# A change to a kernel

A Trainium2 kernel in Tile. Each change is traced through the code before it is run; then its result is given, and at the end why.

## The inputs

The reference program's inputs, by name, type and shape:

~~~text
L0_attn_hidden_states: float32 [2, 512, 512]
L0_attn_Wq: float32 [512, 4096]
L0_attn_bq: float32 [4096]
L0_attn_Wk: float32 [512, 4096]
L0_attn_bk: float32 [4096]
L0_attn_Wv: float32 [512, 4096]
L0_attn_bv: float32 [4096]
L0_attn_Wo: float32 [4096, 512]
L0_attn_bo: float32 [512]
L0_attn_gq: float32 [4096]
L0_attn_gk: float32 [4096]
L0_ffn_W_base: float32 [512, 512]
L0_ffn_b_base: float32 [512]
L0_ffn_W_gate: float32 [8, 512]
L0_ffn_W_thr: float32 [1, 512]
L0_ffn_b_thr: float32 [1]
L0_ffn_A: float32 [8, 16, 512]
L0_ffn_B: float32 [8, 512, 16]
~~~

## The kernel

This version passes the check below.

~~~python
from contextlib import ExitStack
import concourse.bass as bass
import concourse.tile as tile
from concourse import mybir
from concourse.bass import ts
from concourse.bass_isa import ReduceOp
from concourse.masks import make_identity
from concourse._compat import with_exitstack
F32 = mybir.dt.float32
AF = mybir.ActivationFunctionType
ALU = mybir.AluOpType
AX = mybir.AxisListType
P = 128
S = 512
D = 512
H = 32
INNER = H * P
NT = S // P
NK = D // P
GH = 4
E, R = 8, 16
ET = mybir.EngineType
IN_ORDER = {ET.PE, ET.DVE, ET.Activation, ET.Pool}
LN_EPS = 1e-5
RMS_EPS = 1e-6
@with_exitstack
def kernel_body(ctx: ExitStack, tc: tile.TileContext, x, wq, wk, wv, wo, vecs, rows, wbase, gates, bexp, out):
    nc = tc.nc
    B = x.shape[0]
    N = H * B
    const = ctx.enter_context(tc.tile_pool(name="const", bufs=1))
    xpool = ctx.enter_context(tc.tile_pool(name="xpool", bufs=B * NT))
    npool = ctx.enter_context(tc.tile_pool(name="npool", bufs=B * NK))
    vpool = ctx.enter_context(tc.tile_pool(name="vpool", bufs=2 * B * NT))
    qpool = ctx.enter_context(tc.tile_pool(name="qpool", bufs=5))
    kpool = ctx.enter_context(tc.tile_pool(name="kpool", bufs=5))
    opool = ctx.enter_context(tc.tile_pool(name="opool", bufs=GH * B + 10))
    spool = ctx.enter_context(tc.tile_pool(name="spool", bufs=3))
    tmp = ctx.enter_context(tc.tile_pool(name="tmp", bufs=6))
    wpool = ctx.enter_context(tc.tile_pool(name="wpool", bufs=4))
    small = ctx.enter_context(tc.tile_pool(name="small", bufs=4))
    psum = ctx.enter_context(tc.tile_pool(name="psum", bufs=4, space=bass.MemoryType.PSUM))
    dram = ctx.enter_context(tc.tile_pool(name="dram", bufs=1, space=bass.MemoryType.DRAM))
    def tt(name):
        return tmp.tile([P, 512], F32, tag="tmp", name=name)
    def wide(name):
        return spool.tile([P, NT, 512], F32, tag="wide", name=name)
    turn_of = [0]
    def pt(name, tag=None):
        if tag is None:
            tag = ("ps", "aux")[turn_of[0] % 2]
            turn_of[0] += 1
        return psum.tile([P, 512], F32, tag=tag, name=name)
    def load_x(b, t, name):
        xt = xpool.tile([P, D], F32, tag="x", name=f"{name}{b}_{t}")
        nc.sync.dma_start(out=xt, in_=x[b, ts(t, P), :])
        return xt
    def load_w(src, name):
        w = wpool.tile([P, 4, 512], F32, tag="w", name=name)
        nc.sync.dma_start(out=w, in_=src.rearrange("(c p) f -> p c f", p=P))
        return w
    xs = [[load_x(b, t, "x") for t in range(NT)] for b in range(B)]
    wq0 = load_w(wq[:, ts(0, GH * P)], "w_q0")
    ident = const.tile([P, P], F32, tag="ident", name="ident")
    make_identity(nc, ident)
    ones = const.tile([P, P], F32, tag="ones", name="ones")
    nc.gpsimd.memset(ones, 1.0)
    epst = const.tile([P, 3], F32, tag="epst", name="epst")
    nc.gpsimd.memset(epst[:, 0:1], LN_EPS)
    nc.gpsimd.memset(epst[:, 1:2], RMS_EPS)
    nc.gpsimd.memset(epst[:, 2:3], P * RMS_EPS)
    vec = const.tile([P, 5, H], F32, tag="vec", name="vec")
    nc.sync.dma_start(out=vec, in_=vecs)
    bq, bk, bv = (vec[:, i, :] for i in range(3))
    row = const.tile([P, 2 * D + 1], F32, tag="row", name="row")
    nc.sync.dma_start(out=row, in_=rows.partition_broadcast(P))
    bo_b, bbase_b, bthr = row[:, 0:D], row[:, D : 2 * D], row[:, 2 * D : 2 * D + 1]
    nbthr = const.tile([P, 1], F32, tag="nbthr", name="nbthr")
    gate_sb = const.tile([P, NK, E * R + E + 1], F32, tag="gate", name="gate_sb")
    nc.sync.dma_start(out=gate_sb, in_=gates.rearrange("(c p) f -> p c f", p=P))
    bexp_sb = const.tile([P, D], F32, tag="bexp", name="bexp_sb")
    nc.sync.dma_start(out=bexp_sb, in_=bexp)
    def norms(srcs, name):
        waiting = []
        def ready():
            i, mv, rs = waiting.pop(0)
            nc.vector.reciprocal(rs, rs)
            shift = small.tile([P, 1], F32, tag="shift", name=f"shift_{name}_{i}")
            nc.vector.scalar_tensor_tensor(shift, mv[:, 0:1], -1.0, rs, ALU.mult, ALU.mult)
            return i, rs, shift
        for i, src in enumerate(srcs):
            st = small.tile([P, 6], F32, tag="st", name=f"st_{name}_{i}")
            mv = small.tile([P, 2], F32, tag="mv", name=f"mv_{name}_{i}")
            nc.vector.bn_stats(st, src)
            nc.vector.bn_aggr(mv, st)
            rs = small.tile([P, 1], F32, tag="rs", name=f"rs_{name}_{i}")
            nc.scalar.activation(rs, mv[:, 1:2], AF.Sqrt, bias=epst[:, 0:1], scale=1.0)
            waiting.append((i, mv, rs))
            if i > 0:
                yield ready()
        yield ready()
    def norm_transposed(tiles, name, tag):
        n = wide(f"n_{name}")
        pss = [pt(f"nt_{name}_{c}", tag) for c in range(NK)]
        for i, rs, shift in norms(tiles, name):
            nc.scalar.activation(n[:, i, :], tiles[i], AF.Identity, bias=shift, scale=rs)
            for c in range(NK):
                nc.tensor.transpose(pss[c][:, ts(i, P)], n[:, i, ts(c, P)], ident)
        outs = []
        for c in range(NK):
            o = npool.tile([P, 512], F32, tag="nT", name=f"nT_{name}_{c}")
            if c % 2 == 0:
                nc.vector.tensor_copy(o, pss[c])
            else:
                nc.scalar.copy(o, pss[c])
            outs.append(o)
        return outs
    def token_sums(xTs):
        (b11, b21), (b12, b22) = ((xT[0:2], xT[2:4]) for xT in xTs)
        first, second = wide("t12"), wide("t34")
        t1, t2, t3, t4 = first[:, 0:2], first[:, 2:4], second[:, 0:2], second[:, 2:4]
        for c in range(2):
            nc.vector.tensor_tensor(t1[:, c], b12[c], b11[c], ALU.subtract)
            nc.vector.tensor_tensor(t2[:, c], b22[c], t1[:, c], ALU.subtract)
            nc.vector.tensor_tensor(t3[:, c], b22[c], b12[c], ALU.subtract)
            nc.vector.tensor_tensor(t4[:, c], b21[c], t2[:, c], ALU.subtract)
        return [[t[:, c] for c in range(2)] for t in (t1, t2, t3, t4)]
    def weight_sums(w, name):
        a11, a12, a21, a22 = w[:, 0:2, 0:256], w[:, 2:4, 0:256], w[:, 0:2, 256:512], w[:, 2:4, 256:512]
        out = [vpool.tile([P, 2, 256], F32, tag="v", name=f"s{i + 1}_{name}") for i in range(4)]
        s1, s2, s3, s4 = out
        nc.gpsimd.tensor_tensor(s1, a21, a22, ALU.add)
        nc.gpsimd.tensor_tensor(s2, s1, a11, ALU.subtract)
        nc.gpsimd.tensor_tensor(s3, a11, a21, ALU.subtract)
        nc.gpsimd.tensor_tensor(s4, a12, s2, ALU.subtract)
        return [a11, a12, a22] + out
    def project(xTs, sums, w_src, bias, step, name, pool, keep, accs, w):
        G = H // GH
        begun = set()
        parts = weight_sums(w, f"{name}0")
        for g in range(G):
            a11, a12, a22, s1, s2, s3, s4 = parts
            if g + 1 < G:
                w = load_w(w_src[:, ts(g + 1, GH * P)], f"w_{name}{g + 1}")
                parts = weight_sums(w, f"{name}{g + 1}")
            def product(i, a, x, j):
                ps = pt(f"p{i}_{name}{g}_{j}")
                for c in range(2):
                    nc.tensor.matmul(ps, a[:, c, ts(j, P)], x[c], start=(c == 0), stop=(c == 1))
                return ps
            def column(v, j):
                return v[:, g * GH + j : g * GH + j + 1]
            def tile_of(what, j):
                return opool.tile([P, 512], F32, tag="o", name=f"{what}_{name}{g}_{j}")
            def head(b, j):
                return pool.tile([P, 512], F32, tag=name, name=f"{name}{b}_{g * GH + j}")
            def keep_it(o, b, j):
                h = g * GH + j
                nc.sync.dma_start(out=keep[b, h], in_=o)
                if b not in begun:
                    begun.add(b)
                    nc.scalar.activation(accs[b], o, AF.Square)
                else:
                    sq = tt(f"sq_{name}{b}_{h}")
                    nc.scalar.activation(sq, o, AF.Square)
                    nc.gpsimd.tensor_tensor(accs[b], accs[b], sq, ALU.add)
            two = range(2)
            u1 = [tile_of("u1", j) for j in two]
            for j in two:
                ps = product(1, a11, xTs[0][0:2], j)
                nc.scalar.activation(u1[j], ps, AF.Identity, bias=column(bias, j), scale=1.0)
            for j in two:
                ps = product(2, a12, xTs[0][2:4], j)
                o = head(0, j)
                nc.vector.tensor_tensor(o, ps, u1[j], ALU.add)
                keep_it(o, 0, j)
            if len(xTs) < B:
                xTs.append(norm_transposed(xs[1], "a1", "aux"))
                sums.extend(token_sums(xTs))
            t1, t2, t3, t4 = sums
            u2 = [tile_of("u2", j) for j in two]
            for j in two:
                ps = product(6, s2, t2, j)
                nc.vector.tensor_tensor(u2[j], ps, u1[j], ALU.add)
            u3 = [tile_of("u3", j) for j in two]
            for j in two:
                ps = product(7, s3, t3, j)
                nc.vector.scalar_tensor_tensor(u3[j], ps, column(step, j), u2[j], ALU.add, ALU.add)
            for j in two:
                ps = product(4, a22, t4, j)
                o = head(0, j + 2)
                nc.vector.tensor_tensor(o, ps, u3[j], ALU.add)
                keep_it(o, 0, j + 2)
            for j in two:
                ps = product(5, s1, t1, j)
                o = head(1, j + 2)
                nc.vector.tensor_tensor(o, ps, u3[j], ALU.add)
                nc.vector.tensor_tensor(u2[j], ps, u2[j], ALU.add)
                keep_it(o, 1, j + 2)
            for j in two:
                ps = product(3, s4, xTs[1][2:4], j)
                o = head(1, j)
                nc.vector.tensor_tensor(o, ps, u2[j], ALU.add)
                keep_it(o, 1, j)
            yield g
    def attention():
        xTs = [norm_transposed(xs[0], "a0", "aux")]
        nc.vector.tensor_scalar(nbthr, bthr, -1.0, None, ALU.mult)
        gqk = const.tile([P, H], F32, tag="gqk", name="gqk")
        nc.vector.tensor_tensor(gqk, vec[:, 3, :], vec[:, 4, :], ALU.mult)
        same = const.tile([P, 4, 32], F32, tag="same", name="same")
        for i in range(4):
            rows32 = slice(32 * i, 32 * i + 32)
            for j in range(4):
                nc.vector.tensor_copy(same[rows32, j, :], ident[rows32, rows32])
        rqs = [const.tile([P, 512], F32, tag=f"rq{b}", name=f"rq{b}") for b in range(B)]
        rks = [const.tile([P, NT], F32, tag=f"rk{b}", name=f"rk{b}") for b in range(B)]
        keptq = dram.tile([B, H, P, 512], F32, tag="q", name="keptq")
        keptk = dram.tile([B, H, P, 512], F32, tag="k", name="keptk")
        accq = [xpool.tile([P, 512], F32, tag="x", name=f"accq{b}") for b in range(B)]
        acck = [xpool.tile([P, 512], F32, tag="x", name=f"acck{b}") for b in range(B)]
        steps = const.tile([P, 2, H], F32, tag="steps", name="steps")
        for i in range(2):
            of, to = (v.rearrange("p (g j) -> p g j", j=GH) for v in (vec[:, i, :], steps[:, i, :]))
            nc.vector.tensor_tensor(to[:, :, 0:2], of[:, :, 2:4], of[:, :, 0:2], ALU.subtract)
        sums4 = []
        for _ in project(xTs, sums4, wq, bq, steps[:, 0, :], "q", qpool, keptq, accq, wq0):
            pass
        wk0 = load_w(wk[:, ts(0, GH * P)], "w_k0")
        for g in project(xTs, sums4, wk, bk, steps[:, 1, :], "k", kpool, keptk, acck, wk0):
            if g == 0:
                for b in range(B):
                    ssq = pt(f"ssq{b}")
                    nc.tensor.matmul(ssq, ones, accq[b], start=True, stop=True)
                    nc.scalar.activation(rqs[b], ssq, AF.Sqrt, bias=epst[:, 1:2], scale=1.0 / INNER)
                    nc.vector.reciprocal(rqs[b], rqs[b])
        def key_scales(b):
            ssk = pt(f"ssk{b}")
            for t in range(NT):
                nc.tensor.matmul(ssk[:, t : t + 1], acck[b][:, ts(t, P)], ones[:, 0:1], start=True, stop=True)
            nc.scalar.activation(rks[b], ssk[:, 0:NT], AF.Sqrt, bias=epst[:, 2:3], scale=float(P) / INNER)
            nc.vector.reciprocal(rks[b], rks[b])
        vs, wvs, wos = {}, {}, {}
        def load_wv(g):
            if g < H // GH:
                wvs[g] = load_w(wv[:, ts(g, GH * P)], f"wv{g}")
        def load_wo(g):
            wos[g] = load_w(wo[ts(g, GH * P), :], f"wo{g}")
        def values(g, n):
            b, t = divmod(n, NT)
            ps = pt(f"psv{b}_{g}_{t}")
            for c in range(NK):
                nc.tensor.matmul(ps, xTs[b][c][:, ts(t, P)], wvs[g][:, c, :], start=(c == 0), stop=(c == NK - 1))
            v = vpool.tile([P, 512], F32, tag="v", name=f"v{b}_{g}_{t}")
            nc.scalar.copy(v, ps)
            vs[b, g, t] = v
        qs, kk = {}, {}
        def fetch(i):
            h, b = divmod(i, B)
            k = kpool.tile([P, 512], F32, tag="k", name=f"kh{b}_{h}")
            nc.sync.dma_start(out=k, in_=keptk[b, h])
            q = qpool.tile([P, 512], F32, tag="q", name=f"qh{b}_{h}")
            nc.sync.dma_start(out=q, in_=keptq[b, h])
            qs[i], kk[i] = q, k
        def scaled(i):
            h, b = divmod(i, B)
            nc.vector.scalar_tensor_tensor(qs[i], qs[i], gqk[:, h : h + 1], rqs[b], ALU.mult, ALU.mult)
        ss, ms = {}, {}
        def scores(i):
            h, b = divmod(i, B)
            s = wide(f"s{b}_{h}")
            for k in range(NT):
                ps = pt(f"pss{b}_{h}_{k}")
                nc.tensor.matmul(ps, kk[i][:, ts(k, P)], qs[i], start=True, stop=True)
                nc.scalar.activation(s[:, k, :], ps, AF.Copy, scale=rks[b][:, k : k + 1])
            m = tt(f"m{b}_{h}")
            nc.vector.tensor_tensor(m, s[:, 0, :], s[:, 1, :], ALU.max)
            nc.vector.tensor_tensor(m, m, s[:, 2, :], ALU.max)
            nc.vector.tensor_tensor(m, m, s[:, 3, :], ALU.max)
            top = tt(f"top{b}_{h}")
            nc.gpsimd.partition_all_reduce(top, m, P, ReduceOp.max)
            ss[i], ms[i] = s, top
        def sums(i):
            s = ss[i]
            d = tt(f"d{i}")
            nc.vector.tensor_tensor(d, s[:, 0, :], s[:, 1, :], ALU.add)
            nc.vector.tensor_tensor(d, d, s[:, 2, :], ALU.add)
            nc.vector.tensor_tensor(d, d, s[:, 3, :], ALU.add)
            return d
        def turned(i, d):
            dT = tt(f"dT{i}")
            nc.vector.transpose(dT, d)
            part = small.tile([P, 16], F32, tag="part", name=f"part{i}")
            nc.vector.tensor_reduce(part, dT.rearrange("p (j r) -> p j r", r=32), AX.X, ALU.add)
            return part
        def reciprocals(i, part):
            psd = pt(f"psd{i}")
            nc.tensor.matmul(psd[:, 0:16], same.rearrange("p i c -> p (i c)"), part, start=True, stop=True)
            inv = small.tile([P, 16], F32, tag="inv", name=f"inv{i}")
            nc.vector.reciprocal(inv, psd[:, 0:16])
            r = tt(f"r{i}")
            nc.vector.transpose(
                r.rearrange("p (j c) -> p j c", c=32), inv.unsqueeze(2).to_broadcast([P, 16, 32])
            )
            return r
        def exponentials(i):
            s, top = ss[i], ms[i]
            nc.vector.tensor_tensor(s, s, top.unsqueeze(1).to_broadcast([P, NT, 512]), ALU.subtract)
            nc.scalar.activation(s, s, AF.Exp)
        os = {}
        def weighted(i):
            h, b = divmod(i, B)
            g, j = divmod(h, GH)
            po = pt(f"o{b}_{h}")
            for k in range(NT):
                nc.tensor.matmul(po, vs[b, g, k][:, ts(j, P)], ss[i][:, k, :], start=(k == 0), stop=(k == NT - 1))
            return po
        def divided(i, po, r):
            h, b = divmod(i, B)
            o = opool.tile([P, 512], F32, tag="o", name=f"oh{b}_{h}")
            nc.vector.tensor_tensor(o, po, r, ALU.mult)
            nc.scalar.activation(o, o, AF.Identity, bias=bv[:, h : h + 1], scale=1.0)
            os[b, h] = o
        ys = [xpool.tile([P, 512], F32, tag="x", name=f"y{n}") for n in range(B * NT)]
        def outward(g, n, tag=None):
            b, t = divmod(n, NT)
            ps = pt(f"psy{b}_{g}_{t}", tag)
            for j in range(GH):
                o = os[b, g * GH + j]
                nc.tensor.matmul(ps, o[:, ts(t, P)], wos[g][:, j, :], start=(j == 0), stop=(j == GH - 1))
            return lambda: nc.vector.tensor_tensor(ys[n], ps, bo_b if g == 0 else ys[n], ALU.add)
        G = GH * B
        NG = H // GH
        v_tasks = {i: [] for i in range(N)}
        for k in range(NT):
            v_tasks[k // 2].append((0, NT + k))
        for k in range(G):
            v_tasks[2 + k * 6 // G].append((1, k))
        for i in range(G, N - G):
            v_tasks[i].append((i // G + 1, i % G))
        o_tasks = {i: [] for i in range(N)}
        early = G * (NG - 2) * 7 // 8
        for k in range(G * (NG - 1)):
            i = G + k * 8 // 7 if k < early else N - G + (k - early) * G // (G * (NG - 1) - early)
            o_tasks[i].append((k // G, k % G))
        load_wv(0)
        load_wv(1)
        for i in range(3):
            fetch(i)
        for i in range(2):
            scaled(i)
        for n in range(NT):
            if n >= 2:
                key_scales(n - 2)
            values(0, n)
        scores(0)
        exponentials(0)
        for i in range(N):
            g, n = divmod(i, G)
            if i + 3 < N:
                fetch(i + 3)
            if i + 2 < N:
                scaled(i + 2)
            if n == 4:
                load_wo(g)
                load_wv(g + 2)
            d = sums(i)
            if i + 1 < N:
                scores(i + 1)
            adds = [outward(*task) for task in o_tasks[i]]
            for task in v_tasks[i]:
                values(*task)
            part = turned(i, d)
            if i + 1 < N:
                exponentials(i + 1)
            for add in adds:
                add()
            po = weighted(i)
            divided(i, po, reciprocals(i, part))
        again = [[kpool.tile([P, 512], F32, tag="k", name=f"xr{b}_{t}") for t in range(NT)] for b in range(B)]
        for b in range(B):
            for t in range(NT):
                nc.sync.dma_start(out=again[b][t], in_=x[b, ts(t, P), :])
        wb = load_w(wbase, "wb")
        adds = [outward(NG - 1, n, "ps") for n in range(NT)]
        for add in adds:
            add()
        adds = [outward(NG - 1, NT + n, "aux") for n in range(NT)]
        for b in range(B):
            x2 = ys[b * NT : (b + 1) * NT]
            for _ in residual(again[b], x2, f"r{b}"):
                pass
            if b == 0:
                first = ffn(0, x2, wb)
                next(first)
                for add in adds:
                    add()
                next(first)
            else:
                second = ffn(1, x2, wb)
                for part in (second, first, first, second, second):
                    next(part)
                for _ in first:
                    pass
                for _ in second:
                    pass
    def residual(xts, ys, name):
        waiting = []
        def add():
            i, rs = waiting.pop(0)
            nc.vector.scalar_tensor_tensor(ys[i], ys[i], rs, xts[i], ALU.mult, ALU.add)
            return i
        for i, rs, shift in norms(ys, name):
            nc.scalar.activation(xts[i], xts[i], AF.Identity, bias=shift, scale=1.0)
            if waiting:
                yield add()
            waiting.append((i, rs))
        yield add()
    def ffn(b, xs, w):
        xT = norm_transposed(xs, f"f{b}", "ps" if b == 0 else "aux")
        yield
        hs = tmp.tile([P, NT, E * R + E + 1], F32, tag="hs", name=f"hs{b}", bufs=1)
        for t in range(NT):
            ps = pt(f"hg{b}_{t}", "aux")
            for c in range(NK):
                nc.tensor.matmul(
                    ps[:, 0 : E * R + E + 1], xT[c][:, ts(t, P)], gate_sb[:, c, :], start=(c == 0), stop=(c == NK - 1)
                )
            nc.scalar.copy(hs[:, t, :], ps[:, 0 : E * R + E + 1])
        pss = []
        for t in range(NT):
            ps = pt(f"f{b}_{t}", "ps")
            for c in range(NK):
                nc.tensor.matmul(ps, xT[c][:, ts(t, P)], w[:, c, :], start=(c == 0), stop=False)
            pss.append(ps)
        yield
        def sm(name, n=NT):
            return small.tile([P, n], F32, tag=name, name=f"{name}{b}", bufs=1)
        def per_token(v):
            return v.unsqueeze(2).to_broadcast([P, NT, E])
        gl = hs[:, :, E * R : E * R + E]
        mx = sm("gmx")
        nc.vector.tensor_reduce(mx, gl, AX.X, ALU.max)
        ew = small.tile([P, NT, E], F32, tag="ew", name=f"ew{b}", bufs=1)
        nc.vector.tensor_tensor(ew, gl, per_token(mx), ALU.subtract)
        nc.scalar.activation(ew, ew, AF.Exp)
        thr = sm("thr")
        nc.scalar.activation(thr, hs[:, :, E * R + E], AF.Exp, bias=nbthr, scale=-1.0)
        nc.vector.tensor_scalar(thr, thr, 8.0, 8.0, ALU.mult, ALU.add)
        nc.vector.reciprocal(thr, thr)
        se = sm("gse")
        nc.vector.tensor_reduce(se, ew, AX.X, ALU.add)
        nc.vector.reciprocal(se, se)
        nc.vector.tensor_tensor(ew, ew, per_token(se), ALU.mult)
        nc.vector.tensor_tensor(ew, ew, per_token(thr), ALU.subtract)
        nc.vector.tensor_scalar(ew, ew, 0.0, None, ALU.max)
        ws = sm("gws")
        nc.vector.tensor_reduce(ws, ew, AX.X, ALU.add)
        iz = sm("giz")
        nc.vector.tensor_scalar(iz, ws, 0.0, None, ALU.is_equal)
        nc.vector.tensor_tensor(ws, ws, iz, ALU.add)
        nc.vector.reciprocal(ws, ws)
        nc.vector.tensor_scalar(ws, ws, 2.0, None, ALU.mult)
        nc.vector.tensor_tensor(ew, ew, per_token(ws), ALU.mult)
        pst = pt(f"hT{b}", "aux")
        for t in range(NT):
            hw = tt(f"hw{b}_{t}")
            nc.vector.tensor_tensor(
                hw[:, 0 : E * R].rearrange("p (e r) -> p e r", r=R),
                hs[:, t, 0 : E * R].rearrange("p (e r) -> p e r", r=R),
                ew[:, t, :].unsqueeze(2).to_broadcast([P, E, R]),
                ALU.mult,
            )
            nc.tensor.transpose(pst[:, ts(t, P)], hw[:, 0:P], ident)
        yield
        hT = tt(f"hwT{b}")
        nc.scalar.copy(hT, pst)
        zs = []
        for t in range(NT):
            nc.tensor.matmul(pss[t], hT[:, ts(t, P)], bexp_sb, start=False, stop=True)
            z = vpool.tile([P, 512], F32, tag="v", name=f"z{b}_{t}")
            nc.vector.tensor_tensor(z, pss[t], bbase_b, ALU.add)
            zs.append(z)
        yield
        for t in residual(xs, zs, f"z{b}"):
            nc.sync.dma_start(out=out[b, ts(t, P), :], in_=zs[t])
    with tc.manual_schedule(engines=IN_ORDER):
        attention()
def kernel(
    L0_attn_hidden_states, L0_attn_Wq, L0_attn_bq, L0_attn_Wk, L0_attn_bk, L0_attn_Wv, L0_attn_bv, L0_attn_Wo,
    L0_attn_bo, L0_attn_gq, L0_attn_gk, L0_ffn_W_base, L0_ffn_b_base, L0_ffn_W_gate, L0_ffn_W_thr, L0_ffn_b_thr,
    L0_ffn_A, L0_ffn_B,
):
    import numpy as np
    import concourse.bacc as bacc
    from concourse.bass_utils import run_bass_kernel_spmd
    head_vectors = [L0_attn_bq, L0_attn_bk, L0_attn_bv, L0_attn_gq, L0_attn_gk]
    arrays = {
        "x": L0_attn_hidden_states,
        "wq": L0_attn_Wq,
        "wk": L0_attn_Wk,
        "wv": L0_attn_Wv,
        "wo": L0_attn_Wo,
        "vecs": np.stack([np.asarray(v).reshape(H, P).T for v in head_vectors], axis=1),
        "rows": np.concatenate([np.asarray(v).reshape(-1) for v in (L0_attn_bo, L0_ffn_b_base, L0_ffn_b_thr)]),
        "wbase": np.asarray(L0_ffn_W_base).T,
        "gates": np.concatenate(
            [np.asarray(L0_ffn_A).reshape(E * R, D), np.asarray(L0_ffn_W_gate), np.asarray(L0_ffn_W_thr)], axis=0
        ).T,
        "bexp": np.asarray(L0_ffn_B).transpose(0, 2, 1).reshape(E * R, D),
    }
    arrays = {f"in_{k}": np.ascontiguousarray(v) for k, v in arrays.items()}
    shape = arrays["in_x"].shape
    nc = bacc.Bacc("TRN2", target_bir_lowering=False, num_devices=1)
    args = [nc.dram_tensor(k, v.shape, mybir.dt.from_np(v.dtype), kind="ExternalInput").ap() for k, v in arrays.items()]
    args.append(nc.dram_tensor("out", shape, F32, kind="ExternalOutput").ap())
    with tile.TileContext(nc) as tc:
        kernel_body(tc, *args)
    r = run_bass_kernel_spmd(nc, [arrays], core_ids=[0])
    return r.results[0]["out"]
~~~

## The check

Each version is built for the chip and then run in the instruction-level simulator with its race detector on. The run must end, and the outputs must be finite and agree with the reference within bounds. A version can fail by a data race, a semaphore race, a deadlock, NaN or inf, wrong values, a read of memory that it has not written, or a refusal by the build. The simulator fills memory that was never written with NaN and refuses most reads of bytes that still belong to an earlier tile. Tile gives a tile its slot at its first write; tiles of one tag take their slots in the order in which the code first writes them, while other ready work may be reordered; a deadlock over slots is found when the kernel is built.

## Change 1, to the kernel above

~~~diff
--- before.py
+++ after.py
@@ -31,7 +31,7 @@
     const = ctx.enter_context(tc.tile_pool(name="const", bufs=1))
     xpool = ctx.enter_context(tc.tile_pool(name="xpool", bufs=B * NT))
     npool = ctx.enter_context(tc.tile_pool(name="npool", bufs=B * NK))
-    vpool = ctx.enter_context(tc.tile_pool(name="vpool", bufs=2 * B * NT))
+    vpool = ctx.enter_context(tc.tile_pool(name="vpool", bufs=3 * NT))
     qpool = ctx.enter_context(tc.tile_pool(name="qpool", bufs=5))
     kpool = ctx.enter_context(tc.tile_pool(name="kpool", bufs=5))
     opool = ctx.enter_context(tc.tile_pool(name="opool", bufs=GH * B + 10))
@@ -117,14 +117,15 @@
         return outs
     def token_sums(xTs):
         (b11, b21), (b12, b22) = ((xT[0:2], xT[2:4]) for xT in xTs)
-        first, second = wide("t12"), wide("t34")
-        t1, t2, t3, t4 = first[:, 0:2], first[:, 2:4], second[:, 0:2], second[:, 2:4]
+        t1, t2, t3, t4 = (
+            [xpool.tile([P, 512], F32, tag="x", name=f"t{i + 1}_{c}") for c in range(2)] for i in range(4)
+        )
         for c in range(2):
-            nc.vector.tensor_tensor(t1[:, c], b12[c], b11[c], ALU.subtract)
-            nc.vector.tensor_tensor(t2[:, c], b22[c], t1[:, c], ALU.subtract)
-            nc.vector.tensor_tensor(t3[:, c], b22[c], b12[c], ALU.subtract)
-            nc.vector.tensor_tensor(t4[:, c], b21[c], t2[:, c], ALU.subtract)
-        return [[t[:, c] for c in range(2)] for t in (t1, t2, t3, t4)]
+            nc.vector.tensor_tensor(t1[c], b12[c], b11[c], ALU.subtract)
+            nc.vector.tensor_tensor(t2[c], b22[c], t1[c], ALU.subtract)
+            nc.vector.tensor_tensor(t3[c], b22[c], b12[c], ALU.subtract)
+            nc.vector.tensor_tensor(t4[c], b21[c], t2[c], ALU.subtract)
+        return [t1, t2, t3, t4]
     def weight_sums(w, name):
         a11, a12, a21, a22 = w[:, 0:2, 0:256], w[:, 2:4, 0:256], w[:, 0:2, 256:512], w[:, 2:4, 256:512]
         out = [vpool.tile([P, 2, 256], F32, tag="v", name=f"s{i + 1}_{name}") for i in range(4)]
@@ -134,7 +135,7 @@
         nc.gpsimd.tensor_tensor(s3, a11, a21, ALU.subtract)
         nc.gpsimd.tensor_tensor(s4, a12, s2, ALU.subtract)
         return [a11, a12, a22] + out
-    def project(xTs, sums, w_src, bias, step, name, pool, keep, accs, w):
+    def project(xTs, sums, w_src, bias, step, name, pool, keep, accs, w, gain=None):
         G = H // GH
         begun = set()
         parts = weight_sums(w, f"{name}0")
@@ -156,7 +157,6 @@
                 return pool.tile([P, 512], F32, tag=name, name=f"{name}{b}_{g * GH + j}")
             def keep_it(o, b, j):
                 h = g * GH + j
-                nc.sync.dma_start(out=keep[b, h], in_=o)
                 if b not in begun:
                     begun.add(b)
                     nc.scalar.activation(accs[b], o, AF.Square)
@@ -164,6 +164,9 @@
                     sq = tt(f"sq_{name}{b}_{h}")
                     nc.scalar.activation(sq, o, AF.Square)
                     nc.gpsimd.tensor_tensor(accs[b], accs[b], sq, ALU.add)
+                if gain is not None:
+                    nc.scalar.activation(o, o, AF.Copy, scale=gain[:, h : h + 1])
+                nc.sync.dma_start(out=keep[b, h], in_=o)
             two = range(2)
             u1 = [tile_of("u1", j) for j in two]
             for j in two:
@@ -217,14 +220,14 @@
         rks = [const.tile([P, NT], F32, tag=f"rk{b}", name=f"rk{b}") for b in range(B)]
         keptq = dram.tile([B, H, P, 512], F32, tag="q", name="keptq")
         keptk = dram.tile([B, H, P, 512], F32, tag="k", name="keptk")
-        accq = [xpool.tile([P, 512], F32, tag="x", name=f"accq{b}") for b in range(B)]
-        acck = [xpool.tile([P, 512], F32, tag="x", name=f"acck{b}") for b in range(B)]
+        accq = [const.tile([P, 512], F32, tag=f"accq{b}", name=f"accq{b}") for b in range(B)]
+        acck = [const.tile([P, 512], F32, tag=f"acck{b}", name=f"acck{b}") for b in range(B)]
         steps = const.tile([P, 2, H], F32, tag="steps", name="steps")
         for i in range(2):
             of, to = (v.rearrange("p (g j) -> p g j", j=GH) for v in (vec[:, i, :], steps[:, i, :]))
             nc.vector.tensor_tensor(to[:, :, 0:2], of[:, :, 2:4], of[:, :, 0:2], ALU.subtract)
         sums4 = []
-        for _ in project(xTs, sums4, wq, bq, steps[:, 0, :], "q", qpool, keptq, accq, wq0):
+        for _ in project(xTs, sums4, wq, bq, steps[:, 0, :], "q", qpool, keptq, accq, wq0, gqk):
             pass
         wk0 = load_w(wk[:, ts(0, GH * P)], "w_k0")
         for g in project(xTs, sums4, wk, bk, steps[:, 1, :], "k", kpool, keptk, acck, wk0):
@@ -240,20 +243,77 @@
                 nc.tensor.matmul(ssk[:, t : t + 1], acck[b][:, ts(t, P)], ones[:, 0:1], start=True, stop=True)
             nc.scalar.activation(rks[b], ssk[:, 0:NT], AF.Sqrt, bias=epst[:, 2:3], scale=float(P) / INNER)
             nc.vector.reciprocal(rks[b], rks[b])
-        vs, wvs, wos = {}, {}, {}
-        def load_wv(g):
-            if g < H // GH:
-                wvs[g] = load_w(wv[:, ts(g, GH * P)], f"wv{g}")
+        vs, wos = {}, {}
         def load_wo(g):
             wos[g] = load_w(wo[ts(g, GH * P), :], f"wo{g}")
-        def values(g, n):
-            b, t = divmod(n, NT)
-            ps = pt(f"psv{b}_{g}_{t}")
-            for c in range(NK):
-                nc.tensor.matmul(ps, xTs[b][c][:, ts(t, P)], wvs[g][:, c, :], start=(c == 0), stop=(c == NK - 1))
-            v = vpool.tile([P, 512], F32, tag="v", name=f"v{b}_{g}_{t}")
-            nc.scalar.copy(v, ps)
-            vs[b, g, t] = v
+        keptv = dram.tile([B, H // GH, NT, P, 512], F32, tag="v", name="keptv")
+        def value_weights(p):
+            wa, wb = (load_w(wv[:, ts(2 * p + i, GH * P)], f"wv{2 * p + i}") for i in range(2))
+            a11, a12, a21, a22 = ([w[:, i + c, :] for c in range(2)] for w in (wa, wb) for i in (0, 2))
+            s1, s2, s3, s4 = (
+                [vpool.tile([P, 512], F32, tag="v", name=f"s{i + 1}_v{p}_{c}") for c in range(2)] for i in range(4)
+            )
+            for c in range(2):
+                nc.gpsimd.tensor_tensor(s1[c], a21[c], a22[c], ALU.add)
+                nc.gpsimd.tensor_tensor(s2[c], s1[c], a11[c], ALU.subtract)
+                nc.gpsimd.tensor_tensor(s3[c], a11[c], a21[c], ALU.subtract)
+                nc.gpsimd.tensor_tensor(s4[c], a12[c], s2[c], ALU.subtract)
+            return a11, a12, a22, s1, s2, s3, s4
+        def values():
+            t1, t2, t3, t4 = sums4
+            (b11, b21), (_, b22) = ((xT[0:2], xT[2:4]) for xT in xTs)
+            parts = value_weights(0)
+            for p in range(H // GH // 2):
+                a11, a12, a22, s1, s2, s3, s4 = parts
+                for tiles in ((0, 1), (2, 3)):
+                    def product(i, a, x, t):
+                        ps = pt(f"v{i}_{p}_{t}")
+                        for c in range(2):
+                            nc.tensor.matmul(ps, x[c][:, ts(t, P)], a[c], start=(c == 0), stop=(c == 1))
+                        return ps
+                    def tile_of(what, t):
+                        return opool.tile([P, 512], F32, tag="o", name=f"{what}_v{p}_{t}")
+                    def keep(b, half, t, ps, u):
+                        o = tile_of(f"o{b}{half}", t)
+                        nc.vector.tensor_tensor(o, ps, u, ALU.add)
+                        nc.sync.dma_start(out=keptv[b, 2 * p + half, t], in_=o)
+                    u1, u2, u3 = {}, {}, {}
+                    for t in tiles:
+                        ps = product(1, a11, b11, t)
+                        u1[t] = tile_of("u1", t)
+                        nc.scalar.copy(u1[t], ps)
+                    yield
+                    for t in tiles:
+                        keep(0, 0, t, product(2, a12, b21, t), u1[t])
+                    yield
+                    for t in tiles:
+                        ps = product(6, s2, t2, t)
+                        u2[t] = tile_of("u2", t)
+                        nc.vector.tensor_tensor(u2[t], ps, u1[t], ALU.add)
+                    yield
+                    for t in tiles:
+                        ps = product(7, s3, t3, t)
+                        u3[t] = tile_of("u3", t)
+                        nc.vector.tensor_tensor(u3[t], ps, u2[t], ALU.add)
+                    yield
+                    for t in tiles:
+                        keep(0, 1, t, product(4, a22, t4, t), u3[t])
+                    yield
+                    for t in tiles:
+                        ps = product(5, s1, t1, t)
+                        keep(1, 1, t, ps, u3[t])
+                        nc.vector.tensor_tensor(u2[t], ps, u2[t], ALU.add)
+                    if tiles[0] > 0 and p + 1 < H // GH // 2:
+                        parts = value_weights(p + 1)
+                    yield
+                    for t in tiles:
+                        keep(1, 0, t, product(3, s4, b22, t), u2[t])
+                    yield
+        def fetch_v(b, g):
+            for t in range(NT):
+                v = vpool.tile([P, 512], F32, tag="v", name=f"v{b}_{g}_{t}")
+                nc.sync.dma_start(out=v, in_=keptv[b, g, t])
+                vs[b, g, t] = v
         qs, kk = {}, {}
         def fetch(i):
             h, b = divmod(i, B)
@@ -264,7 +324,7 @@
             qs[i], kk[i] = q, k
         def scaled(i):
             h, b = divmod(i, B)
-            nc.vector.scalar_tensor_tensor(qs[i], qs[i], gqk[:, h : h + 1], rqs[b], ALU.mult, ALU.mult)
+            nc.gpsimd.tensor_tensor(qs[i], qs[i], rqs[b], ALU.mult)
         ss, ms = {}, {}
         def scores(i):
             h, b = divmod(i, B)
@@ -283,9 +343,9 @@
         def sums(i):
             s = ss[i]
             d = tt(f"d{i}")
-            nc.vector.tensor_tensor(d, s[:, 0, :], s[:, 1, :], ALU.add)
-            nc.vector.tensor_tensor(d, d, s[:, 2, :], ALU.add)
-            nc.vector.tensor_tensor(d, d, s[:, 3, :], ALU.add)
+            nc.gpsimd.tensor_tensor(d, s[:, 0, :], s[:, 1, :], ALU.add)
+            nc.gpsimd.tensor_tensor(d, d, s[:, 2, :], ALU.add)
+            nc.gpsimd.tensor_tensor(d, d, s[:, 3, :], ALU.add)
             return d
         def turned(i, d):
             dT = tt(f"dT{i}")
@@ -331,45 +391,43 @@
             return lambda: nc.vector.tensor_tensor(ys[n], ps, bo_b if g == 0 else ys[n], ALU.add)
         G = GH * B
         NG = H // GH
-        v_tasks = {i: [] for i in range(N)}
-        for k in range(NT):
-            v_tasks[k // 2].append((0, NT + k))
-        for k in range(G):
-            v_tasks[2 + k * 6 // G].append((1, k))
-        for i in range(G, N - G):
-            v_tasks[i].append((i // G + 1, i % G))
         o_tasks = {i: [] for i in range(N)}
         early = G * (NG - 2) * 7 // 8
         for k in range(G * (NG - 1)):
             i = G + k * 8 // 7 if k < early else N - G + (k - early) * G // (G * (NG - 1) - early)
             o_tasks[i].append((k // G, k % G))
-        load_wv(0)
-        load_wv(1)
-        for i in range(3):
-            fetch(i)
-        for i in range(2):
-            scaled(i)
-        for n in range(NT):
-            if n >= 2:
-                key_scales(n - 2)
-            values(0, n)
-        scores(0)
-        exponentials(0)
+        v_steps = values()
+        steps_of_v, kept_back = 7 * 2 * NG // 2, 14
+        for n in range(steps_of_v - kept_back):
+            next(v_steps)
+            if n in (1, 2):
+                key_scales(n - 1)
+            if n == steps_of_v - kept_back - 6:
+                for i in range(3):
+                    fetch(i)
+                for i in range(2):
+                    scaled(i)
+            if n == steps_of_v - kept_back - 4:
+                scores(0)
+                exponentials(0)
+        for b in range(B):
+            fetch_v(b, 0)
         for i in range(N):
             g, n = divmod(i, G)
             if i + 3 < N:
                 fetch(i + 3)
-            if i + 2 < N:
-                scaled(i + 2)
-            if n == 4:
+            if n == 2:
                 load_wo(g)
-                load_wv(g + 2)
+            if n >= G - 2 and g + 1 < NG:
+                fetch_v(n - G + 2, g + 1)
             d = sums(i)
             if i + 1 < N:
                 scores(i + 1)
+            if i + 2 < N:
+                scaled(i + 2)
+            for _ in range(14 * (i + 1) // G - 14 * i // G if i < G else 0):
+                next(v_steps)
             adds = [outward(*task) for task in o_tasks[i]]
-            for task in v_tasks[i]:
-                values(*task)
             part = turned(i, d)
             if i + 1 < N:
                 exponentials(i + 1)
~~~

### Trace

**Step 1. The hunks, in order.** B = 2, NT = NK = 4, GH = 4, H = 32, N = 64, G = 8, NG = 8.
- `vpool` goes from 16 to `3 * NT` = 12 slots of 2 KiB.
- `token_sums`: t1 to t4 become eight `[P, 512]` tiles of `xpool` tag "x" (8 slots), no longer two "wide" tiles.
- `project` and `keep_it`: new `gain`; the DMA to `keep` moves after the squares and an in-place ACT scale.
- `accq`, `acck` move from `xpool` to `const`, four tags of 2 KiB.
- The q call passes `gqk`.
- `values` becomes a generator with the seven-product scheme; `keptv` in DRAM; `value_weights` takes eight "v" tiles; `fetch_v` takes four "v" tiles.
- `scaled` and `sums` move to Pool.
- The driver: 56 steps, 14 of them kept back into i = 0..7; `fetch_v` calls; `load_wo` at n == 2.

**Step 2. Space.** `vpool` loses 4 × 2048 = 8192 bytes per partition. `const` gains 4 × 2048 = 8192. No other SBUF pool alters its `bufs` or widest tile. The total is unchanged, so no refusal for space.

**Step 3. Tag "x".** Do t1..t4 find slots? The eight `xs` tiles are last read by the `Identity` activations of `norm_transposed`, for b = 1 just before `sums.extend(token_sums(xTs))`. The transposes and copies behind `xTs` depend on those activations, so all eight slots can come free before the t writes. The next users are `ys`, first written by the adds of `o_tasks[8]`. The t tiles' last reads are value products, and `14 * (i + 1) // G - 14 * i // G` gives 1, 2, 2, 2, 1, 2, 2, 2 for i = 0..7, a sum of 14. All reads precede i = 8 in PE order. Closed.

**Step 4. The gain.** `gqk` is written on DVE before `project` begins. On `o`: DVE add, `Square` on ACT into `accs[b]` or `sq`, then `Copy` with a `[P, 1]` scale in place, then the DMA. Tile orders these by access. The squares see the unscaled q, as before; `rqs` keeps its meaning. `scaled` multiplies by `rqs[b]` only, which completes the same product. An activation `Copy` with a per-partition scale is the form `scores` already has, and the Trainium skill's ScalarE page allows pointer operands for scale. Values agree.

**Step 5. Accumulators.** `accs[b]` is first written whole by `AF.Square` when `b not in begun`; the later Pool adds read written bytes. Closed by that branch.

**Step 6. Value algebra.** The unpacking runs (wa,0), (wa,2), (wb,0), (wb,2): a11 and a12 are the first column group's contraction halves, a21 and a22 the second's. This is the layout of `weight_sums`. Products: u1 = a11·b11; batch 0 first half = u1 + a12·b21; u2 = u1 + s2·t2; u3 = u2 + s3·t3; batch 0 second = u3 + a22·t4; batch 1 second = u3 + s1·t1; batch 1 first = u2 + s1·t1 + s4·b22. With `keep(0, 0)`, `keep(0, 1)`, `keep(1, 1)`, `keep(1, 0)` each lands at `2 * p + half`. No bias belongs here, since `divided` adds `bv`. Correct.

**Step 7. Pool operands.** The moved `scaled` and `sums` and the weight sums read and write SBUF tiles only; the PSUM rule is not touched.

**Step 8. Weights pool.** Four slots. `value_weights(p + 1)` loads two beside the two in use. `load_wo(0)` at i = 2 takes a slot of wv4 or wv5, whose p = 2 readers ended in the prelude. Fits.

**Step 9. Step count.** `values` yields 7 × 2 × 4 = 56 times, and `steps_of_v` is 7 * 2 * 8 // 2 = 56. The prelude runs n = 0..41, that is p = 0, 1, 2 entirely. Calls 42..55, all of p = 3, are left for the loop.

**Step 10. Tag "v" inside the generator.** Does `value_weights(p + 1)` fit beside the old sums? It follows product 5 of tiles (2, 3), after the last uses of s1, s2 and s3; only the two s4 tiles are live. Need 8 + 2 = 10 of 12. It fits. For p = 2 the call comes at n = 28 + 7 + 5 = 40, in the prelude. So at the end of the prelude eight "v" slots belong to s1..s4 of p = 3.

**Step 11. Tag "v" across the driver loop.** Next come `fetch_v(0, 0)` and `fetch_v(1, 0)`, eight tiles more. Are 16 tiles live against 12 slots? Four are free after p = 2's s4 release, and v0_0_0..3 take them. Tiles v1_0_0..3 must wait for s tiles to be released.

When does that happen? Each s tile of p = 3 is read by both `tiles` groups. Numbering p = 3's steps 0..13, last reads are: s2 at step 9, s3 at 10, s1 at 12, s4 at 13. Cumulative steps after i = 0, 1, 2, 3, 4, 5 are 1, 3, 5, 7, 8, 10. The first release is step 9, issued in i = 5.

Could v0_0 give slots instead? h = 0..3 all belong to g = 0, and `weighted(2)`, `weighted(4)` and `weighted(6)` read `vs[0, 0, k]`, so they stay live until i = 6.

**Step 12. Who waits?** `weighted(1)` has h = 0, b = 1, g = 0 and reads `vs[1, 0, k]`. It stands at the end of trip i = 1 on PE. PE is in `IN_ORDER`, and the body runs under `tc.manual_schedule(engines=IN_ORDER)`, so step 9's matmuls of trip 5 come after it. The cycle: `weighted(1)` waits for the DMA of v1_0_*; that DMA waits for a slot; the slot waits for product 6 of tiles (2, 3); that product stands behind `weighted(1)` on PE.

Could another allocation order escape? Both v sets and all s sums must be live when `weighted(1)` runs: 8 + 4 + 4 = 16. No assignment fits 12. Even the first tile, v1_0_0, has no slot, since the eight s and four v0 tiles fill all of them. Writing the s tiles later would break their code order in the tag.

**Step 13. Remaining places.** `opool`: up to eight `oh` tiles of g = 0 with u1, u2, u3 and outgoing o tiles of a pair; 18 slots cover the retained ones, and o tiles leave by DMA. `scaled(i + 2)` on Pool follows `scores(i + 1)`; the q tile it scales is used only in trip i + 1's `scores(i + 2)`. DRAM reads of `keptv` for g = 0 follow the p = 0 writes by Tile's tracking. Nothing worse appears.

**Step 14. Weighing.** The slot cycle on tag "v" holds on every schedule, because PE order is fixed and the demand is 16 against 12. Slot deadlocks are found when the kernel is built, before any simulation. No earlier refusal for space or operands was found. The forecast is a deadlock over `vpool` slots at `weighted(1)`.

Verdict before the run: it deadlocks (chance of passing: 4 in 100).

### Result

The version deadlocked.

~~~text
DeadlockException: Deadlock detected!
Tile wo2_3958 (needed by I-3959, InstDMACopy from kernel.py::60) is waiting for a slot of tag 'w' of pool 'wpool' (bufs=4); all of that tag's slots are held by wo0_2972, wo1_3514, wv6_2792, wv7_2794.
Tile v1_0_0_2832 (needed by I-2833, InstDMACopy from kernel.py::315) is waiting for a slot of tag 'v' of pool 'vpool' (bufs=12); all of that tag's slots are held by s1_v3_0_2796, s1_v3_1_2797, s2_v3_0_2798, s2_v3_1_2799, s3_v3_0_2800, s3_v3_1_2801, s4_v3_0_2802, s4_v3_1_2803, v0_0_0_2824, v0_0_1_2826, v0_0_2_2828, v0_0_3_2830.
Tile kh0_4_3172 (needed by I-3173, InstDMACopy from kernel.py::321) is waiting for a slot of tag 'k' of pool 'kpool' (bufs=5); all of that tag's slots are held by kh0_2_2898, kh0_3_3040, kh1_1_2840, kh1_2_2968, kh1_3_3114.
Tile qh0_4_3174 (needed by I-3175, InstDMACopy from kernel.py::323) is waiting for a slot of tag 'q' of pool 'qpool' (bufs=5); all of that tag's slots are held by qh0_2_2900, qh0_3_3042, qh1_1_2842, qh1_2_2970, qh1_3_3116.
If the tiles on a line above must be live at the same time, raise bufs= for their tag or give some of them another tag.
  line 575, in kernel: with tile.TileContext(nc) as tc:
~~~

## Trying a fix

Step 11 found this: v1_0_0 waits because eight s tiles of p = 3 and v0_0_0..3 hold all 12 "v" slots, closing step 12's cycle. The wo2, kh0_4 and qh0_4 lines follow. Keeping back three steps leaves only s1 and s4: 4 + 8 = 12.

~~~diff
--- before.py
+++ after.py
@@ -398,5 +398,5 @@
             o_tasks[i].append((k // G, k % G))
         v_steps = values()
-        steps_of_v, kept_back = 7 * 2 * NG // 2, 14
+        steps_of_v, kept_back = 7 * 2 * NG // 2, 3
         for n in range(steps_of_v - kept_back):
             next(v_steps)
@@ -426,5 +426,5 @@
             if i + 2 < N:
                 scaled(i + 2)
-            for _ in range(14 * (i + 1) // G - 14 * i // G if i < G else 0):
+            for _ in range(kept_back * (i + 1) // G - kept_back * i // G if i < G else 0):
                 next(v_steps)
             adds = [outward(*task) for task in o_tasks[i]]
~~~

The prelude now ends after step 10 of p = 3, so s2 and s3 release four slots before fetch_v. Steps 11, 12 and 13 fall in trips 2, 5 and 7, before weighted(8) needs the next values and before ys need the t slots. The fit of 12 in 12 has no spare slot, but SBUF does not grow. A numerical or race fault hidden by the deadlock is the remaining risk. Chance of passing: 87 in 100.

The patched version passed the check.

The pass confirms the count: with s1 and s4 left, 12 slots hold the tiles. It does not show that three is the largest number that could be kept back, and the patched version was not run on a chip. The patch cures the fault for the check. It gives up 11 of the 14 steps meant to run between the attention trips.

## Why change 1 failed

The rule, from the check's account of slots and the printed code, is that tiles which must be live together need as many slots in their tag, and an in-order engine cannot reach a releasing read that stands behind the reader still waiting. Before the change `values` took no sum tiles for v, so the value tiles had the 16 slots of tag "v" to themselves from the end of `project` until the `z` tiles of `ffn`.

On a chip. The build stops while the instructions are being ordered, so no program exists and nothing reaches a chip.

The trace in hindsight. The forecast was right, and by the real cause. Steps 10 to 12 decided it; their step counts, last reads and demand of 16 against 12 hold when recounted. Step 13's claim on `keptv` rested on Tile's dependency tracking and was not tested by the failing build. The patched version ran through those reads and passed with the race detector on. The trace named no second fault, and the run of the patched version showed none.

To carry over. When a change shrinks a tag's `bufs` or puts new tiles in that tag, count the tiles live at once where two phases overlap. Find on the in-order engine the first reader of the tile left without a slot, and check whether the reads that free one stand behind it.
